# A change to a kernel

A Trainium2 kernel in raw Bass. Each change is traced through the code before it is run; then its result is given, and at the end why.

## The inputs

The reference program's inputs, by name, type and shape:

~~~text
L0_attn_x: float32 [8, 512, 128]
L0_attn_Wq: float32 [128, 128]
L0_attn_bq: float32 [128]
L0_attn_Wk: float32 [128, 128]
L0_attn_bk: float32 [128]
L0_attn_Wv: float32 [128, 128]
L0_attn_bv: float32 [128]
L0_attn_Wo: float32 [128, 128]
L0_attn_bo: float32 [128]
L0_ffn_gate_w: float32 [8, 128]
L0_ffn_gate_b: float32 [8]
L0_ffn_w1: float32 [8, 128, 176]
L0_ffn_b1: float32 [8, 176]
L0_ffn_w3: float32 [8, 128, 176]
L0_ffn_b3: float32 [8, 176]
L0_ffn_w2: float32 [8, 176, 128]
L0_ffn_b2: float32 [8, 128]
L0_ffn_sw1: float32 [128, 176]
L0_ffn_sb1: float32 [176]
L0_ffn_sw3: float32 [128, 176]
L0_ffn_sb3: float32 [176]
L0_ffn_sw2: float32 [176, 128]
L0_ffn_sb2: float32 [128]
L0_c: float32 [8, 128]
L0_wmod: float32 [128, 768]
~~~

## The kernel

This version passes the check below. Parts that the changes do not touch are left out, as marked.

~~~python
from contextlib import ExitStack
import concourse.bass as bass
from concourse import mybir
F32 = mybir.dt.float32
BF16 = mybir.dt.bfloat16
U32 = mybir.dt.uint32
ALU = mybir.AluOpType
ACT = mybir.ActivationFunctionType
AX_X = mybir.AxisListType.X
P = 128
B, N, D = 8, 512, 128
NH, DH, TOP = 16, 8, 32
NQ = N // P
E, HID = 8, 176
FT = -(-(E + 1) * HID // P)
SCALE = DH ** -0.5
EPS = 1e-5
MASKED = -1e30
TAKEN = -1e38
QH, QL = 4, P // 4
NG = NH // QH
STEPS = 4
TILES = tuple((15 - 2 * s, 14 - 2 * s, 2 * s + 1, 2 * s) for s in range(STEPS))
KEYS = tuple(tuple(QL * (j + 1) for j in step) for step in TILES)
AT = tuple(tuple(sum(n[:k]) for k in range(4)) for n in KEYS)
COLS = sum(KEYS[0])
NC_ = 3
CHUNK_OF = (0, 1, 2, 2)
PS_AT = tuple((0, 512, 1024, 1024 + n[2]) for n in KEYS)
BLOCKS = tuple(tuple(j // 4 + 1 for j in step) for step in TILES)
BLOCK_AT = tuple(tuple(sum(n[:k]) for k in range(4)) for n in BLOCKS)
NB = sum(BLOCKS[0])
BLOCK_CHUNKS = tuple(((0, n[0]), (n[0], n[0] + n[1]), (n[0] + n[1], NB)) for n in BLOCKS)
SEARCHED = (3, 4, 4, 4)
PAIRS = 8
ROUNDS = TOP // 8
def search_count(s, r, replaced, k):
    n = SEARCHED[s]
    return (0 if r == 0 else 4 + n + 2 * n * (r - 1)) + ((4 if r == 0 else n) if replaced else 0) + k + 1
SEARCH = tuple(search_count(s, ROUNDS - 1, True, SEARCHED[s] - 1) for s in range(STEPS))
def before(counts, G, s):
    if s < 0:
        G, s = G - 1, s + STEPS
    return sum(counts) * G + sum(counts[:s])
ROUTE = 12
WHOLE = 32
FIRST_FFN = 6
VALUES_FIRST = (3, 4, FIRST_FFN + 1)
LATE = FT - (NH - FIRST_FFN)
def run(*parts):
    for _ in zip(*parts, strict=True):
        pass
def after(eng, sem, value):
    if isinstance(value, int) and value <= 0:
        return
    eng.wait_ge(sem, value)
def apart(eng, sem, value):
    after(eng, sem, value)
    if not isinstance(value, int):
        eng.nop(nofuse=True)
def build_program(nc, x_d, weights, parts_d, out_d):
    ctx = ExitStack()
    with ctx:
        def sb(name, shape, dt=F32):
            return ctx.enter_context(nc.sbuf_tensor(name, shape, dt))
        def ps(name, shape):
            return ctx.enter_context(nc.psum_tensor(name, shape, F32))
        def sem(name):
            return ctx.enter_context(nc.semaphore(name))
        W = {}
        for name, ap in weights.items():
            W[name] = sb("w_" + name, list(ap.shape))
        ident = W["ident"]
        identb = sb("identb", [P, P], BF16)
        cmaskb = sb("cmaskb", [P, QL], BF16)
        c_tanh = sb("c_tanh", [P, B])
        c_half = sb("c_half", [P, B])
        c_silu = sb("c_silu", [P, B])
        mod = sb("mod", [P, 6, B])
        g_sign = sb("g_sign", [P, 2, B])
        g_neg = sb("g_neg", [P, 2, B])
        bo_all = sb("bo_all", [P, 1])
        ga_bo = sb("ga_bo", [P, B])
        minus_half = sb("minus_half", [P, NQ])
        xin = sb("xin", [P, NQ, D])
        xres = sb("xres", [P, NQ, D])
        stats = sb("stats", [P, 2, NQ, 6])
        meanvar = sb("meanvar", [P, 2, NQ, 2])
        veps = sb("veps", [P, 2, NQ])
        rstd = sb("rstd", [P, 2, NQ])
        mrs = sb("mrs", [P, 2, NQ])
        nmr = sb("nmr", [P, 2, NQ])
        xn1 = sb("xn1", [P, NQ, D])
        xn2 = sb("xn2", [P, NQ, D])
        hT = sb("hT", [P, N])
        KQ = sb("KQ", [P, 2, N])
        PART = sb("PART", [P, 2, 3, N], BF16)
        KS = sb("KS", [P, NH // 2, N], BF16)
        QS = sb("QS", [P, NH // 2, N], BF16)
        QB = sb("QB", [P, 2, 2, N // QL, P], BF16)
        VX = sb("VX", [P, NQ, NH, DH + 1])
        S = sb("S", [P, STEPS, COLS])
        WORK = sb("WORK", [P, STEPS, COLS])
        TOPV = sb("TOPV", [P, STEPS, 4, TOP])
        NMAX = sb("NMAX", [P, STEPS, 4])
        E1 = sb("E1", [P, STEPS, NB * P])
        PT = sb("PT", [P, NB * P])
        OW = QH * (DH + 1)
        ORAW = sb("ORAW", [P, 2, 4 * STEPS, OW])
        rsum = sb("rsum", [P, 4 * STEPS])
        rown = sb("rown", [P, 4 * STEPS, QH])
        osb = sb("osb", [P, 4 * STEPS, D])
        OT = sb("OT", [P, N])
        yT = sb("yT", [P, N])
        x2 = sb("x2", [P, NQ, D])
        h2T = sb("h2T", [P, N])
        rmax = sb("rmax", [P, NQ])
        rdif = sb("rdif", [P, NQ, E])
        rexp = sb("rexp", [P, NQ, E])
        rs = sb("rs", [P, NQ])
        rinv = sb("rinv", [P, NQ])
        rscore = sb("rscore", [P, NQ, E])
        rbias = sb("rbias", [P, NQ, E])
        rtop = sb("rtop", [P, NQ, 8])
        ridx = sb("ridx", [P, NQ, 8], U32)
        ridf = sb("ridf", [P, NQ, 2])
        rhit = sb("rhit", [P, 2, NQ, E])
        rw = sb("rw", [P, NQ, P])
        rhb = sb("rhb", [P, 2, NQ, E], BF16)
        rrem = sb("rrem", [P, NQ, E])
        rwT = sb("rwT", [WHOLE + E + 1, N])
        rwTb = sb("rwTb", [3 * (E + 1), N], BF16)
        selb = sb("selb", [3 * (E + 1), FT * P], BF16)
        fa = sb("fa", [P, 2, N])
        fc = sb("fc", [P, 2, N])
        ft = sb("ft", [P, 2, N])
        fr = sb("fr", [P, 2, N])
        fh = sb("fh", [P, 2, N])
        zT = sb("zT", [P, N])
        osum = sb("osum", [P, NQ, D])
        pS = ps("pS", [P, NC_ * 512])
        pT = ps("pT", [P, 512])
        F0 = ps("F0", [P, 512])
        F1 = ps("F1", [P, 512])
        pY = ps("pY", [P, 512])
        pO = ps("pO", [P, 512])
        names = """w_loaded ffn_loaded xin_loaded xres_loaded stored
            const_ready vx_ones rw_ready setup_act setup_dve setup_pe
            scores scopied nmax_done e1_done e2_done search p_done pt_full pt_evac pv_done o_evac zeroed spread
            k_full q_full k_evac q_evac k_split q_split split_k split_q parts_stored rsplit sel_ready v_full v_evac
            bn1 rstd1 ln1_done ln1T_full hT_done
            norm_done OT_full OT_evac wo_full yT_done att_full res_done bn2 rstd2 ln2_done ln2T_full h2T_done
# ... lines 153 to 158 left out
        TAIL = [(B - 2, t) for t in range(FT - LATE, FT)] + [(B - 1, t) for t in range(FT)]
# ... lines 160 to 163 left out
        def xrows(d, b):
            return d[bass.ds(b, 1), :, :].rearrange("o (q p) d -> p (o q) d", p=P)
        @block.sync
        def _(sp):
            def load_x(b):
                after(sp, s["ln1_done"], b)
                sp.dma_start(xin[:, :, :], xrows(x_d, b)).then_inc(s["xin_loaded"], 16)
            def load_xres(b):
                after(sp, s["res_done"], b)
                sp.dma_start(xres[:, :, :], xrows(x_d, b)).then_inc(s["xres_loaded"], 16)
            def store(b):
                sp.wait_ge(s["fin_done"], b + 1)
                sp.dma_start(xrows(out_d, b), osum[:, :, :]).then_inc(s["stored"], 16)
            def store_parts(bb):
                for hp in range(NH // 2):
                    after(sp, stacked[hp], 64 * bb)
                for side, split in enumerate(("k_split", "q_split")):
                    sp.wait_ge(s[split], bb + 1)
                    for a in range(3):
                        n = min(3, PAIRS - 3 * a)
                        src = PART[:, side, 0:n, :] if side == 0 else \
                            PART[:, side, a:a + 1, :].to_broadcast([P, n, N])
                        sp.dma_start(parts_d[side, 3 * a:3 * a + n, :, :].rearrange("t p n -> p t n"), src)\
                            .then_inc(s["parts_stored"], 16)
                apart(sp, s["parts_stored"], 96 * (bb + 1))
            def load_stacks(bb):
                for hp in range(NH // 2):
                    after(sp, s["scores"], NC_ * (NH * (bb - 1) + QH * (hp // 2) + STEPS))
                    for side, dst in enumerate((KS, QS)):
                        for e in range(2):
                            rows = DH * (2 * hp + e)
                            sp.dma_start(dst[64 * e:64 * e + 64, hp, :], parts_d[side, :, rows:rows + DH, :])\
                                .then_inc(stacked[hp], 16)
            def batch(b, old, next_x, prep):
                if old:
                    store(b - 2)
                load_xres(b)
                if next_x:
                    load_x(b + 2)
                if prep:
                    store_parts(b + 1)
                    load_stacks(b + 1)
# ... lines 206 to 214 left out
            for name in ffn_names[1:]:
                sp.dma_start(W[name][:, :], weights[name]).then_inc(s["ffn_loaded"], 16)
            batch(0, False, True, True)
            batch(1, False, True, True)
            with sp.Fori(2, B - 2) as b:
                batch(b, True, True, True)
            batch(B - 2, True, False, True)
            batch(B - 1, True, False, False)
            store(B - 2)
            store(B - 1)
# ... lines 225 to 227 left out
        def split(eng, bb, side):
            evac, step, done = (("k_evac", "split_k", "k_split"), ("q_evac", "split_q", "q_split"))[side]
            eng.wait_ge(s[evac], bb + 1)
            eng.tensor_tensor(KQ[:, side, :], KQ[:, side, :], PART[:, side, 0, :], ALU.subtract).then_inc(s[step], 1)
            apart(eng, s[step], 2 * bb + 1)
            eng.tensor_copy(PART[:, side, 1, :], KQ[:, side, :]).then_inc(s[step], 1)
            eng.wait_ge(s[step], 2 * bb + 2)
            eng.tensor_tensor(PART[:, side, 2, :], KQ[:, side, :], PART[:, side, 1, :], ALU.subtract)\
                .then_inc(s[done], 1)
        @block.gpsimd
        def _(pool):
# ... lines 239 to 251 left out
            def rsqrt(ln, bb):
                bn, step, done = (("bn1", "rsqrt1_step", "rstd1"), ("bn2", "rsqrt2_step", "rstd2"))[ln]
                apart(pool, s[bn], bb + 1)
                pool.tensor_scalar(veps[:, ln, :], meanvar[:, ln, :, 1], EPS, 1.0, ALU.add, ALU.mult).then_inc(s[step], 1)
                pool.wait_ge(s[step], 3 * bb + 1)
                pool.tensor_tensor(rstd[:, ln, :], veps[:, ln, :], minus_half[:, :], ALU.pow).then_inc(s[step], 1)
                pool.wait_ge(s[step], 3 * bb + 2)
                pool.tensor_tensor(mrs[:, ln, :], meanvar[:, ln, :, 0], rstd[:, ln, :], ALU.mult).then_inc(s[step], 1)
                apart(pool, s[step], 3 * bb + 3)
                pool.tensor_scalar(nmr[:, ln, :], mrs[:, ln, :], -1.0, 1.0, ALU.mult, ALU.mult).then_inc(s[done], 1)
            def neg_max(G, st):
                apart(pool, s["search"], before(SEARCH, G, st) + search_count(st, 0, False, 3))
                pool.tensor_scalar(NMAX[:, st, :], TOPV[:, st, :, 0], -SCALE, 1.0, ALU.mult,
                                   ALU.mult).then_inc(s["nmax_done"], 1)
            def normalise(b, g):
                G = NG * b + g
# ... lines 268 to 291 left out
            def keep_selected(G, st):
                for k in range(SEARCHED[st]):
                    n, at, to = KEYS[st][k], AT[st][k], P * BLOCK_AT[st][k]
                    pool.wait_ge(s["e2_done"], before(SEARCHED, G, st) + k + 1)
                    pool.tensor_tensor(E1[:, st, to:to + n], E1[:, st, to:to + n], WORK[:, st, at:at + n],
                                       ALU.subtract).then_inc(s["p_done"], 1)
            def linear_product(T, tp):
                pool.wait_ge(s["c_done"], T + 1)
                pool.tensor_tensor(fa[:, tp, :], fa[:, tp, :], fc[:, tp, :], ALU.mult).then_inc(s["u_done"], 1)
            def weigh(T, tp):
                apart(pool, s["t_done"], T + 1)
                pool.tensor_scalar(ft[:, tp, :], ft[:, tp, :], 1.0, 1.0, ALU.add, ALU.mult).then_inc(s["t1_done"], 1)
                pool.wait_ge(s["r_done"], T + 1)
                pool.tensor_tensor(fa[:, tp, :], fa[:, tp, :], fr[:, tp, :], ALU.mult).then_inc(s["v_done"], 1)
                pool.wait_ge(s["v_done"], T + 1)
                pool.tensor_tensor(fh[:, tp, :], fa[:, tp, :], ft[:, tp, :], ALU.mult).then_inc(s["h_done"], 1)
            def expert_tile(b, t):
                T = FT * b + t
                if t > 1:
                    weigh(T - 1, (t - 1) % 2)
                if t < FT:
                    linear_product(T, t % 2)
            def batch(b, prep, ffn, old):
                for h in range(NH):
                    g, st = h // STEPS, h % STEPS
                    G = NG * b + g
                    neg_max(G, st)
                    if prep and h == 1:
                        rsqrt(0, b + 1)
                    if prep and h == 5:
                        split(pool, b + 1, 0)
                    if ffn and h == 5:
                        rsqrt(1, b - 1)
                    if prep and h == 5:
                        split(pool, b + 1, 1)
                    if ffn and h == FIRST_FFN + 1:
                        split_weights(b - 1)
                    if ffn and h >= FIRST_FFN:
                        expert_tile(b - 1, h - FIRST_FFN)
                    elif old and h <= LATE:
                        expert_tile(b - 2, FT - LATE + h)
                    if st == 2 and g:
# ... lines 334 to 336 left out
                    keep_selected(G, st)
                    if ffn and h == FIRST_FFN + 1:
                        weigh(FT * (b - 1), 0)
                    if not ffn and h == NH // 2:
# ... lines 341 to 343 left out
            rsqrt(0, 0)
            batch(0, True, False, False)
            batch(1, True, True, False)
            with pool.Fori(2, B - 1) as b:
                batch(b, True, True, True)
            batch(B - 1, False, True, True)
            weigh(FT * (B - 1) - LATE - 1, (FT - LATE - 1) % 2)
            normalise(B - 1, NG - 1)
# ... lines 352 to 354 left out
        def _(dve):
            def step(b, g, st, between):
                G, n_search = NG * b + g, SEARCHED[st]
                H = STEPS * G + st
                start = before(SEARCH, G, st)
                for r in range(ROUNDS):
# ... lines 361 to 370 left out
                    for k in range(n_search):
                        n, at = KEYS[st][k], AT[st][k]
                        if r == 0 and k == 0:
                            apart(dve, s["p_done"], before(SEARCHED, G, st - 3))
                        apart(dve, s["search"], start + search_count(st, r, False, k))
                        dve.match_replace(out=WORK[:, st, at:at + n], in_to_replace=TOPV[:, st, k, 8 * r:8 * r + 8],
                                          in_values=src[:, st, at:at + n], imm_value=TAKEN).then_inc(s["search"], 1)
                    between(r)
            def statistics(ln, src, bb, done):
                step_sem = s["stat_step"] if ln == 0 else s["sub_step"]
                for q in range(NQ):
                    dve.bn_stats(stats[:, ln, q, :], src[:, q, :]).then_inc(step_sem, 1)
                for q in range(NQ):
                    apart(dve, step_sem, 4 * bb + q + 1)
                    last = dve.bn_aggr(meanvar[:, ln, q, :], stats[:, ln, q, :])
                last.then_inc(s[done], 1)
            def invert_sums(b, g):
                G = NG * b + g
                dve.wait_ge(s["o_evac"], STEPS * (G + 1))
                after(dve, s["norm_done"], G)
                dve.reciprocal(rsum[:, :], ORAW[:, g % 2, :, DH]).then_inc(s["rsum_done"], 1)
            def finish(fb, x2=x2):
                dve.wait_ge(s["zT_full"], fb + 1)
                after(dve, s["stored"], 16 * fb)
                dve.tensor_tensor(osum[:, :, :], x2[:, :, :], pY[:, :].rearrange("p (q d) -> p q d", q=NQ),
                                  ALU.add).then_inc(s["fin_done"], 1)
            def residual(b, x2=x2):
                dve.wait_ge(s["att_full"], b + 1)
                dve.wait_ge(s["xres_loaded"], 16 * (b + 1))
                if not (isinstance(b, int) and b == B - 1):
                    after(dve, s["fin_done"], b)
                dve.tensor_tensor(x2[:, :, :], xres[:, :, :], F0[:, :].rearrange("p (q d) -> p q d", q=NQ),
                                  ALU.add).then_inc(s["res_done"], 1)
                apart(dve, s["res_done"], b + 1)
                statistics(1, x2, b, "bn2")
            def logits_minus_max(b):
                logits = F1[:, 0:NQ * E].rearrange("p (q e) -> p q e", q=NQ)
                dve.wait_ge(s["log_full"], b + 1)
                dve.tensor_reduce(rmax[:, :], logits, AX_X, ALU.max).then_inc(s["route"], 1)
                dve.wait_ge(s["route"], ROUTE * b + 1)
                dve.tensor_tensor(rdif[:, :, :], logits, rmax[:, :].unsqueeze(2).to_broadcast([P, NQ, E]),
                                  ALU.subtract).then_inc(s["rsub_done"], 1)
            def routing(b):
                at = [ROUTE * b + 1]
                def link_step(ins):
                    ins.then_inc(s["route"], 1)
                    at[0] = at[0] + 1
                def settle():
                    apart(dve, s["route"], at[0])
# ... lines 420 to 452 left out
                dve.tensor_copy(rw[:, :, WHOLE:WHOLE + E], rdif[:, :, :]).then_inc(s["rw_done"], 1)
            def batch(b, prep, ffn, old):
                for h in range(NH):
                    g, st = h // STEPS, h % STEPS
                    def others(r):
                        if h == 0 and r == 3 and prep:
                            dve.wait_ge(s["xin_loaded"], 16 * (b + 2))
                            statistics(0, xin, b + 1, "bn1")
                        if h == 1 and r == 3 and ffn:
                            invert_sums(b - 1, NG - 1)
                        if st == 2 and r == 1 and g:
                            invert_sums(b, g - 1)
                        if h == 5 and r == 3 and old:
                            finish(b - 2)
                        if ffn:
# ... lines 468 to 475 left out
            def link(ins):
                at[0] += 1
                ins.then_inc(s["setup_dve"], 1)
                dve.wait_ge(s["setup_dve"], at[0])
# ... lines 480 to 500 left out
            split(dve, 0, 1)
            batch(0, True, False, False)
            batch(1, True, True, False)
            with dve.Fori(2, B - 1) as b:
                batch(b, True, True, True)
            batch(B - 1, False, True, True)
            def tail_product(n):
                dve.wait_ge(s["tail_up3"], n + 1)
                after(dve, s["tail_t"], n - 1)
                after(dve, s["tail_g"], n - 1)
                dve.wait_ge(s["tail_a"], n + 1)
                t = TAIL[n][1]
                dve.scalar_tensor_tensor(out=fc[:, n % 2, :], in0=up3_bank[n % 2], scalar=W["b3"][:, t:t + 1],
                                         in1=fa[:, n % 2, :], op0=ALU.add, op1=ALU.mult).then_inc(s["tail_u"], 1)
# ... lines 515 to 546 left out
        def _(act):
            def copy_scores(G, st):
                if st >= STEPS:
                    G, st = G + 1, st - STEPS
                H = STEPS * G + st
                for i in range(NC_):
                    act.wait_ge(s["scores"], NC_ * H + i + 1)
                    if i == 0:
                        after(act, s["search"], before(SEARCH, G - 1, st) + search_count(st, 0, True, SEARCHED[st] - 1))
                        after(act, s["e1_done"], 4 * (H - 3))
                    at, n = AT[st][i], COLS - AT[st][i] if i == 2 else KEYS[st][i]
                    act.activation(S[:, st, at:at + n], pS[:, 512 * i:512 * i + n], ACT.Copy).then_inc(s["scopied"], 1)
            def exp_all(G, st):
                H = STEPS * G + st
                act.wait_ge(s["nmax_done"], H + 1)
                after(act, s["pt_full"], NC_ * (H - 3))
                for k in range(4):
                    n, at, to = KEYS[st][k], AT[st][k], P * BLOCK_AT[st][k]
                    act.activation(E1[:, st, to:to + n], S[:, st, at:at + n], ACT.Exp,
                                   bias=NMAX[:, st, k:k + 1], scale=SCALE).then_inc(s["e1_done"], 1)
            def exp_rest(G, st):
                for k in range(SEARCHED[st]):
                    n, at = KEYS[st][k], AT[st][k]
                    act.wait_ge(s["search"], before(SEARCH, G, st) + search_count(st, ROUNDS - 1, True, k))
                    act.activation(WORK[:, st, at:at + n], WORK[:, st, at:at + n], ACT.Exp,
                                   bias=NMAX[:, st, k:k + 1], scale=SCALE).then_inc(s["e2_done"], 1)
            def evacuate_chunk(G, st, i):
                if st < 0:
                    G, st = G - 1, st + STEPS
                H = STEPS * G + st
                lo, hi = (P * n for n in BLOCK_CHUNKS[st][i])
                act.wait_ge(s["pt_full"], NC_ * H + i + 1)
                if i == 0:
                    after(act, s["pv_done"], H)
                act.activation(PT[:, lo:hi], pT[:, 0:hi - lo], ACT.Copy).then_inc(s["pt_evac"], 1)
            def spread(G, g, bb, st):
                for piece in ((0, 1), (2, 3), (), ())[st]:
                    p, e = piece // 2, piece % 2
                    own = QL * (2 * p + e)
                    if e == 0:
                        act.wait_ge(stacked[2 * g + p], 64 * (bb + 1))
                    after(act, s["scores"], NC_ * STEPS * (G - 1))
                    act.activation(QB[:, g % 2, p, :, own:own + QL],
                                   QS[:, 2 * g + p, :].rearrange("r (j c) -> r j c", c=QL), ACT.Copy,
                                   scale=W["rows"][:, e:e + 1]).then_inc(s["spread"], 1)
            def evacuate_outputs(G, g, st):
                if st < 0:
                    G, g, st = G - 1, g - 1, st + STEPS
                act.wait_ge(s["pv_done"], STEPS * G + st + 1)
                after(act, s["norm_done"], G - 1)
                act.activation(ORAW[:, g % 2, 4 * st:4 * st + 4, :], pO[:, 0:4 * OW].rearrange("p (k c) -> p k c", k=4),
                               ACT.Copy).then_inc(s["o_evac"], 1)
            def linear_1(T, t, tp):
                act.wait_ge(s["up1_full"], T + 1)
                act.activation(fa[:, tp, :], F0[:, :], ACT.Identity, bias=W["b1"][:, bass.ds(t, 1)])\
                    .then_inc(s["a_done"], 1)
            def linear_3(T, t, tp):
                act.wait_ge(s["up3_full"], T + 1)
                act.activation(fc[:, tp, :], F1[:, :], ACT.Identity, bias=W["b3"][:, bass.ds(t, 1)])\
                    .then_inc(s["c_done"], 1)
            def half_tanh(T, tp):
                act.wait_ge(s["u_done"], T + 1)
                act.activation(ft[:, tp, :], fa[:, tp, :], ACT.Tanh, scale=0.5).then_inc(s["t_done"], 1)
            def expert_weights(T, tp):
                act.wait_ge(s["gate_full"], T + 1)
                act.activation(fr[:, tp, :], F0[:, :], ACT.Copy).then_inc(s["r_done"], 1)
            def layer_norm(ln, src, dst, bb, rstd_sem, done):
                act.wait_ge(s[rstd_sem], bb + 1)
                for q in range(NQ):
                    ins = act.activation(dst[:, q, :], src[:, q, :], ACT.Identity, bias=nmr[:, ln, q:q + 1],
                                         scale=rstd[:, ln, q:q + 1])
                ins.then_inc(s[done], 1)
            def modulate_1(bb, bank):
                act.wait_ge(s["ln1T_full"], bb + 1)
                after(act, s["v_full"], bb)
                act.activation(hT[:, :], bank[:, :], ACT.Identity, bias=mod[:, 0, bass.ds(bb, 1)],
                               scale=mod[:, 1, bass.ds(bb, 1)]).then_inc(s["hT_done"], 1)
            def evacuate_kq(bb, side, bank):
                full, bias, done = (("k_full", "bk", "k_evac"), ("q_full", "bq", "q_evac"))[side]
                act.wait_ge(s[full], bb + 1)
                after(act, s["parts_stored"], 96 * bb)
                act.activation(KQ[:, side, :], bank[:, :], ACT.Identity, bias=W[bias][:, 0:1])
                act.activation(PART[:, side, 0, :], bank[:, :], ACT.Identity, bias=W[bias][:, 0:1])\
                    .then_inc(s[done], 1)
            def evacuate_v(bb):
                act.wait_ge(s["v_full"], bb + 1)
                after(act, s["pv_done"], NH * bb)
                act.activation(VX[:, :, :, 0:DH], F0[:, :].rearrange("p (q h d) -> p q h d", q=NQ, d=DH),
                               ACT.Copy).then_inc(s["v_evac"], 1)
            def evacuate_OT(b):
                act.wait_ge(s["OT_full"], b + 1)
                act.activation(OT[:, :], F1[:, :], ACT.Copy).then_inc(s["OT_evac"], 1)
            def gate_attention(b):
                act.wait_ge(s["wo_full"], b + 1)
                act.activation(yT[:, :], F1[:, :], ACT.Identity, bias=ga_bo[:, bass.ds(b, 1)],
                               scale=mod[:, 2, bass.ds(b, 1)]).then_inc(s["yT_done"], 1)
            def modulate_2(b):
                act.wait_ge(s["ln2T_full"], b + 1)
                act.activation(h2T[:, :], F0[:, :], ACT.Identity, bias=mod[:, 3, bass.ds(b, 1)],
                               scale=mod[:, 4, bass.ds(b, 1)]).then_inc(s["h2T_done"], 1)
            def router_exp(b):
                act.wait_ge(s["rsub_done"], b + 1)
                act.activation(rexp[:, :, :], rdif[:, :, :], ACT.Exp).then_inc(s["rexp_done"], 1)
            def route_rows(b):
                act.wait_ge(s["rwT_full"], b + 1)
                act.activation(rwTb[:, :], F0[0:3 * (E + 1), :], ACT.Copy)
                act.activation(rwT[WHOLE:WHOLE + E + 1, :], F0[WHOLE:WHOLE + E + 1, :], ACT.Copy)\
                    .then_inc(s["rwT_done"], 1)
            def gate_experts(b):
                act.wait_ge(s["y_full"], b + 1)
                act.activation(zT[:, :], pY[:, :], ACT.Copy, scale=mod[:, 5, bass.ds(b, 1)]).then_inc(s["z_done"], 1)
            def probs(G, g, st):
                for i in range(NC_):
                    evacuate_chunk(G, st, i)
                    yield
                evacuate_outputs(G, g, st)
                yield
            def expert_tile(b, t):
                T, tp = FT * b + t, t % 2
                if t > 1:
                    expert_weights(T - 1, 1 - tp)
                if t != 1:
                    yield
                if t < FT:
                    linear_1(T, t, tp)
                yield
                if t < FT:
                    linear_3(T, t, tp)
                yield
                if t == 0:
                    router_exp(b)
                if t == 1:
                    route_rows(b)
                    yield
                    expert_weights(T - 1, 1 - tp)
                if t < FT:
                    half_tanh(T, tp)
                yield
            def next_kq(bb, k_bank, q_bank):
                modulate_1(bb, q_bank)
                yield
                evacuate_kq(bb, 0, k_bank)
                yield
                evacuate_kq(bb, 1, q_bank)
                yield
                yield
            def attention_out(b):
                evacuate_OT(b)
                yield
                gate_attention(b)
                yield
                yield
                yield
            def norm_2(b, x2=x2):
                layer_norm(1, x2, xn2, b, "rstd2", "ln2_done")
                modulate_2(b)
            def experts_out(b):
                gate_experts(b)
                yield
                yield
                yield
                yield
            def search_exps(G, st):
                yield
                exp_all(G, st)
                yield
                yield
                yield
            def batch(b, prep, ffn, old):
                for h in range(NH):
                    g, st = h // STEPS, h % STEPS
                    G = NG * b + g
                    if h < NH - 2 or prep:
                        copy_scores(G, st + 2)
                    beside = []
                    if old and h <= LATE:
                        beside.append(expert_tile(b - 2, FT - LATE + h))
                    if prep and h == 3:
                        layer_norm(0, xin, xn1, b + 1, "rstd1", "ln1_done")
                    if ffn and h == 3:
                        beside.append(attention_out(b - 1))
                    if old and h == 4:
                        beside.append(experts_out(b - 2))
                    if prep and h == 4:
                        beside.append(next_kq(b + 1, F1, F1))
                    if ffn and h >= FIRST_FFN:
                        beside.append(expert_tile(b - 1, h - FIRST_FFN))
                    if h or ffn:
                        beside.insert(0 if h in VALUES_FIRST else len(beside), probs(G, g, st - 1))
                    beside.append(search_exps(G, st))
                    run(*beside)
                    if ffn and h == 5:
                        norm_2(b - 1)
                    if h == 0:
                        evacuate_v(b)
                    if g < NG - 1:
                        spread(G + 1, g + 1, b, st)
                    elif prep:
                        spread(G + 1, 0, b + 1, st)
                    exp_rest(G, st)
            for name in act_names:
                act.dma_start(W[name][:, :], weights[name]).then_inc(s["w_loaded"], 16)
            act.wait_ge(s["w_loaded"], n_attn_loads)
            act.activation(c_tanh[:, :], W["cT"][:, :], ACT.Tanh, scale=0.5).then_inc(s["setup_act"], 1)
            layer_norm(0, xin, xn1, 0, "rstd1", "ln1_done")
            act.wait_ge(s["setup_dve"], SETUP_DVE)
            modulate_1(0, F1)
            evacuate_kq(0, 0, F0)
            evacuate_kq(0, 1, F1)
            act.wait_ge(s["const_ready"], 5)
            for st in range(STEPS):
                spread(0, 0, 0, st)
            copy_scores(0, 0)
            copy_scores(0, 1)
            act.wait_ge(s["vx_ones"], 1)
            act.wait_ge(s["zeroed"], 1)
            batch(0, True, False, False)
            act.wait_ge(s["ffn_loaded"], n_ffn_loads)
            batch(1, True, True, False)
            with act.Fori(2, B - 1) as b:
                batch(b, True, True, True)
            batch(B - 1, False, True, True)
            def tail_linear(n):
                act.wait_ge(s["tail_up1"], n + 1)
                if n < 2:
                    act.wait_ge(s["h_done"], FT * (B - 1) - LATE - 1 + n)
                else:
                    act.wait_ge(s["tail_u"], n - 1)
                t = TAIL[n][1]
                act.activation(fa[:, n % 2, :], up1_bank[n % 2], ACT.Identity, bias=W["b1"][:, t:t + 1])\
                    .then_inc(s["tail_a"], 1)
            def tail_tanh(n):
                act.wait_ge(s["tail_u"], n + 1)
                after(act, s["tail_g"], n - 1)
                act.activation(ft[:, n % 2, :], fc[:, n % 2, :], ACT.Tanh, scale=0.5).then_inc(s["tail_t"], 1)
            expert_weights(FT * (B - 1) - LATE - 1, (FT - LATE - 1) % 2)
            run(probs(NG * B, 0, -1))
            tail_linear(0)
            tail_linear(1)
            tail_tanh(0)
            evacuate_OT(B - 1)
            tail_tanh(1)
            tail_linear(2)
            gate_attention(B - 1)
            tail_tanh(2)
            gate_experts(B - 2)
            act.wait_ge(s["tail_up3"], LATE)
            norm_2(B - 1, xin)
            router_exp(B - 1)
            tail_linear(LATE)
            tail_linear(LATE + 1)
            for n in range(LATE, len(TAIL)):
                tail_tanh(n)
                if n == LATE:
                    act.wait_ge(s["tail_gate"], LATE)
                    route_rows(B - 1)
                if n + 2 < len(TAIL):
                    tail_linear(n + 2)
            gate_experts(B - 1)
        @block.tensor
        def _(pe):
            def four_transposes(dst, src):
                for q in range(NQ):
                    ins = pe.transpose(dst[:, P * q:P * q + P], src[:, q, :] if len(src.shape) == 3
                                       else src[:, P * q:P * q + P], ident[:, :])
                return ins
            def scores(b, h):
                g, st = h // STEPS, h % STEPS
                G = NG * b + g
                H = STEPS * G + st
                if st == 0:
                    for p in range(2):
                        pe.wait_ge(stacked[2 * g + p], 64 * (b + 1))
                    pe.wait_ge(s["spread"], 4 * (G + 1))
                for k, j in enumerate(TILES[st]):
                    n, at = KEYS[st][k], PS_AT[st][k]
                    if k < 3:
                        after(pe, s["scopied"], NC_ * (H - 1) + CHUNK_OF[k] + 1)
                    for p in range(2):
                        pe.matmul(pS[:, at:at + n], QB[:, g % 2, p, j, :], KS[:, 2 * g + p, 0:n],
                                  start=p == 0, stop=False)
                    ins = pe.matmul(pS[:, at + n - QL:at + n], identb[:, :], cmaskb[:, :], start=False, stop=True)
                    if k != 2:
                        ins.then_inc(s["scores"], 1)
            def values(b, h):
                g, st = h // STEPS, h % STEPS
                G = NG * b + g
                H = STEPS * G + st
                def transposes(i):
                    lo, hi = BLOCK_CHUNKS[st][i]
                    pe.wait_ge(s["p_done"], before(SEARCHED, G, st) + (1, 2, SEARCHED[st])[i])
                    if i == 2 and SEARCHED[st] == 3:
                        pe.wait_ge(s["e1_done"], 4 * (H + 1))
                    after(pe, s["pt_evac"], NC_ * H + i)
                    for c in range(lo, hi):
                        ins = pe.transpose(pT[:, P * (c - lo):P * (c - lo) + P], E1[:, st, P * c:P * c + P], ident[:, :])
                    ins.then_inc(s["pt_full"], 1)
                def product(k):
                    pe.wait_ge(s["pt_evac"], NC_ * H + CHUNK_OF[k] + 1)
                    if k == 0:
                        pe.wait_ge(s["v_evac"], b + 1)
                        after(pe, s["o_evac"], H)
                    for kb in range(BLOCKS[st][k]):
                        at = P * (BLOCK_AT[st][k] + kb)
                        ins = pe.matmul(pO[:, OW * k:OW * k + OW], PT[:, at:at + P], VX[:, kb, QH * g:QH * g + QH, :],
                                        start=kb == 0, stop=kb == BLOCKS[st][k] - 1)
                    return ins
                transposes(0)
                yield
                transposes(1)
                product(0)
                yield
                transposes(2)
                product(1)
                yield
                product(2)
                product(3).then_inc(s["pv_done"], 1)
                yield
            def norm_1(bb):
                pe.wait_ge(s["ln1_done"], bb + 1)
                four_transposes(F1, xn1).then_inc(s["ln1T_full"], 1)
            def next_kq(bb, k_bank, q_bank):
                pe.wait_ge(s["hT_done"], bb + 1)
                if k_bank is F0:
                    pe.wait_ge(s["setup_dve"], SETUP_DVE)
                pe.matmul(k_bank[:, :], W["wkT"][:, :], hT[:, :], start=True, stop=True).then_inc(s["k_full"], 1)
                yield
                if k_bank is q_bank:
                    pe.wait_ge(s["k_evac"], bb + 1)
                pe.matmul(q_bank[:, :], W["wqT"][:, :], hT[:, :], start=True, stop=True).then_inc(s["q_full"], 1)
                yield
                yield
                yield
            def project_v(bb):
                for q in range(NQ):
                    ins = pe.matmul(F0[:, P * q:P * q + P], hT[:, P * q:P * q + P], W["wvT"][:, :], start=True, stop=True)
                ins.then_inc(s["v_full"], 1)
            def outputs_transposed(b):
                pe.wait_ge(s["norm_done"], NG * (b + 1))
                after(pe, s["c_done"], FT * b - (LATE if isinstance(b, int) and b == B - 1 else 0))
                for slot, j in enumerate(j for step in TILES for j in step):
                    ins = pe.matmul(F1[:, QL * j:QL * j + QL], osb[:, slot, :],
                                    W["ident32"][:, :], start=True, stop=True)
                ins.then_inc(s["OT_full"], 1)
            def attention_out(b):
                pe.wait_ge(s["OT_evac"], b + 1)
                pe.matmul(F1[:, :], W["woT"][:, :], OT[:, :], start=True, stop=True).then_inc(s["wo_full"], 1)
                yield
                pe.wait_ge(s["yT_done"], b + 1)
                after(pe, s["r_done"], FT * b - (LATE if isinstance(b, int) and b == B - 1 else 0))
                if not (isinstance(b, int) and b == B - 1):
                    pe.wait_ge(s["v_evac"], b + 2)
                four_transposes(F0, yT).then_inc(s["att_full"], 1)
                yield
                yield
                yield
            def norm_2_and_logits(b):
                pe.wait_ge(s["ln2_done"], b + 1)
                four_transposes(F0, xn2).then_inc(s["ln2T_full"], 1)
                pe.wait_ge(s["h2T_done"], b + 1)
                if not isinstance(b, int) or b < B - 2:
                    pe.wait_ge(s["q_evac"], b + 3)
                for q in range(NQ):
                    ins = pe.matmul(F1[:, E * q:E * q + E], h2T[:, P * q:P * q + P], W["gwT"][:, :], start=True, stop=True)
                ins.then_inc(s["log_full"], 1)
            def up1(T, t):
                pe.matmul(F0[:, :], W["w1"][:, P * t:P * t + P], h2T[:, :], start=True, stop=True)\
                    .then_inc(s["up1_full"], 1)
            def up3(T, t):
                pe.matmul(F1[:, :], W["w3"][:, P * t:P * t + P], h2T[:, :], start=True, stop=True)\
                    .then_inc(s["up3_full"], 1)
            def gate(T, t):
                pe.matmul(F0[:, :], selb[:, P * t:P * t + P], rwTb[:, :], start=True, stop=True)\
                    .then_inc(s["gate_full"], 1)
            def down(T, t, b):
                pe.wait_ge(s["h_done"], T + 1)
                if t == 0:
                    after(pe, s["fin_done"], b)
                pe.matmul(pY[:, :], W["w2"][:, P * t:P * t + P], fh[:, t % 2, :], start=t == 0, stop=False)\
                    .then_inc(s["w2_done"], 1)
            def expert_tile(b, t):
                T = FT * b + t
                if t:
                    pe.wait_ge(s["a_done"], T)
                if t > 1:
                    if t == 2:
                        pe.wait_ge(s["r_done"], T - 1)
                    gate(T - 1, t - 1)
                    down(T - 2, t - 2, b)
                if t != 1:
                    yield
                if t < FT:
                    if t > 1:
                        pe.wait_ge(s["r_done"], T)
                    up1(T, t)
                yield
                if t < FT:
                    if t:
                        pe.wait_ge(s["c_done"], T)
                    else:
                        pe.wait_ge(s["rsub_done"], b + 1)
                    up3(T, t)
                yield
                if t == 1:
                    pe.wait_ge(s["rsplit"], 6 * (b + 1))
                    pe.wait_ge(s["a_done"], T + 1)
                    four_transposes(F0, rw).then_inc(s["rwT_full"], 1)
                    yield
                    pe.wait_ge(s["rwT_done"], b + 1)
                    gate(T - 1, t - 1)
                yield
            def biases(b):
                pe.matmul(pY[:, :], W["b2"][WHOLE:WHOLE + E + 1, :], rwT[WHOLE:WHOLE + E + 1, :], start=False, stop=True).then_inc(s["y_full"], 1)
            def experts_out(b):
                yield
                pe.wait_ge(s["z_done"], b + 1)
                four_transposes(pY, zT).then_inc(s["zT_full"], 1)
                yield
                yield
                yield
            def batch(b, prep, ffn, old):
                for h in range(NH):
                    t = h - FIRST_FFN
                    if h < NH - 2:
                        scores(b, h + 2)
                    elif prep:
                        scores(b + 1, h + 2 - NH)
                    if ffn and h == 3:
                        outputs_transposed(b - 1)
                    if prep and h == 4:
                        if ffn:
                            pe.wait_ge(s["yT_done"], b)
                        norm_1(b + 1)
                    if old and h == 4:
                        down(FT * (b - 1) - 1, FT - 1, b - 2)
                        biases(b - 2)
                    beside = []
                    if old and h <= LATE:
                        if h == 1:
                            pe.wait_ge(s["v_evac"], b + 1)
                        beside.append(expert_tile(b - 2, FT - LATE + h))
                    if ffn and h == 3:
                        beside.append(attention_out(b - 1))
                    if old and h == 4:
                        beside.append(experts_out(b - 2))
                    if prep and h == 4:
                        beside.append(next_kq(b + 1, F1, F1))
                    if ffn and h >= FIRST_FFN:
                        beside.append(expert_tile(b - 1, h - FIRST_FFN))
                    if h or ffn:
                        beside.insert(0 if h in VALUES_FIRST else len(beside),
                                      values(b, h - 1) if h else values(b - 1, NH - 1))
                        run(*beside)
                    if ffn and h == 5:
                        norm_2_and_logits(b - 1)
                    if h == 0:
                        if old:
                            pe.wait_ge(s["a_done"], FT * (b - 1) - LATE + 1)
                        else:
                            pe.wait_ge(s["k_evac"], b + 1)
                        project_v(b)
            pe.wait_ge(s["w_loaded"], n_attn_loads)
            pe.wait_ge(s["setup_dve"], 2)
            for m in range(6):
                pe.matmul(F0[:, B * m:B * m + B], W["wmod"][:, D * m:D * m + D], c_silu[:, :], start=True, stop=True)
            pe.matmul(F0[:, 6 * B:6 * B + 1], W["woT"][:, :], W["bv"][:, :], start=True, stop=True)\
                .then_inc(s["setup_pe"], 1)
            norm_1(0)
            run(next_kq(0, F0, F1))
            pe.wait_ge(s["const_ready"], 7)
            scores(0, 0)
            scores(0, 1)
            batch(0, True, False, False)
            pe.wait_ge(s["ffn_loaded"], n_ffn_loads)
            pe.wait_ge(s["sel_ready"], 1)
            batch(1, True, True, False)
            with pe.Fori(2, B - 1) as b:
                batch(b, True, True, True)
            batch(B - 1, False, True, True)
            def tail_up(n):
                after(pe, s["tail_a"], n - 1)
                after(pe, s["tail_u"], n - 1)
                t = TAIL[n][1]
                pe.matmul(up1_bank[n % 2], W["w1"][:, P * t:P * t + P], h2T[:, :], start=True, stop=True)\
                    .then_inc(s["tail_up1"], 1)
                pe.matmul(up3_bank[n % 2], W["w3"][:, P * t:P * t + P], h2T[:, :], start=True, stop=True)\
                    .then_inc(s["tail_up3"], 1)
            def tail_gate(n):
                after(pe, s["tail_h"], n)
                t = TAIL[n][1]
                pe.matmul(pO[:, :], selb[:, P * t:P * t + P], rwTb[:, :], start=True, stop=True)\
                    .then_inc(s["tail_gate"], 1)
            def tail_down(n):
                pe.wait_ge(s["tail_h"], n + 1)
                b, t = TAIL[n]
                if t == 0:
                    pe.wait_ge(s["fin_done"], b)
                pe.matmul(pY[:, :], W["w2"][:, P * t:P * t + P], fh[:, n % 2, :], start=t == 0, stop=False)\
                    .then_inc(s["tail_down"], 1)
            T = FT * (B - 1) - LATE - 1
            pe.wait_ge(s["a_done"], T + 1)
            gate(T, FT - LATE - 1)
            down(T - 1, FT - LATE - 2, B - 2)
            run(values(B - 1, NH - 1))
            pe.wait_ge(s["scopied"], NC_ * NH * B)
            tail_up(0)
            pe.wait_ge(s["pt_evac"], NC_ * NH * B)
            tail_up(1)
            pe.wait_ge(s["o_evac"], NH * B)
            tail_gate(0)
            down(T, FT - LATE - 1, B - 2)
            outputs_transposed(B - 1)
            tail_down(0)
            tail_gate(1)
            attention = attention_out(B - 1)
            next(attention)
            tail_up(2)
            tail_down(1)
            tail_gate(2)
            next(attention)
            tail_down(2)
            biases(B - 2)
            norm_2_and_logits(B - 1)
            run(experts_out(B - 2))
            tail_up(LATE)
            tail_up(LATE + 1)
            pe.wait_ge(s["rsplit"], 6 * B)
            four_transposes(F0, rw).then_inc(s["rwT_full"], 1)
            pe.wait_ge(s["rwT_done"], B)
            for n in range(LATE, len(TAIL)):
                tail_gate(n)
                if n + 2 < len(TAIL):
                    tail_up(n + 2)
                tail_down(n)
            biases(B - 1)
            run(experts_out(B - 1))
SETUP_DVE = 17
_INS = ["L0_attn_x", "L0_c", "L0_wmod"]
def kernel(**inputs):
    import numpy as np
    import concourse.bacc as bacc
    from concourse.bass_utils import run_bass_kernel_spmd as run
    a = {k: np.asarray(v) for k, v in inputs.items()}
    def col(v):
        return v.reshape(P, 1)
    def hidden(w, sw):
        w = np.concatenate([w, sw[None]], 0).transpose(1, 0, 2).reshape(D, (E + 1) * HID)
        return np.pad(w, ((0, 0), (0, FT * P - w.shape[1])))
    def hidden_col(bv, sbv):
        v = np.concatenate([bv, sbv[None]], 0).reshape(-1)
        return np.pad(v, (0, FT * P - v.size)).reshape(FT, P).T
    w2 = np.concatenate([a["L0_ffn_w2"], a["L0_ffn_sw2"][None]], 0).reshape((E + 1) * HID, D)
    w2 = np.pad(w2, ((0, FT * P - w2.shape[0]), (0, 0))).reshape(FT, P, D).transpose(1, 0, 2).reshape(P, FT * D)
    sel = np.zeros((E + 1, FT * P), np.float32)
    for e in range(E + 1):
        sel[e, e * HID:(e + 1) * HID] = 0.5
    b2 = np.concatenate([a["L0_ffn_b2"], a["L0_ffn_sb2"][None]], 0)
    w = {
        "cT": a["L0_c"].T, "wmod": a["L0_wmod"], "ident": np.eye(P, dtype=np.float32),
        "cmask": np.tile(np.triu(np.full((QL, QL), MASKED, np.float32), 1), (QH, 1)),
        "rows": np.repeat(np.eye(2, dtype=np.float32), P // 2, 0), "own": np.repeat(np.eye(QH, dtype=np.float32), QL, 0),
        "ident32": np.tile(np.eye(QL, dtype=np.float32), (QH, 1)),
        "wqT": a["L0_attn_Wq"].T, "wkT": a["L0_attn_Wk"].T, "wvT": a["L0_attn_Wv"].T, "woT": a["L0_attn_Wo"].T,
        "bq": col(a["L0_attn_bq"]), "bk": col(a["L0_attn_bk"]), "bv": col(a["L0_attn_bv"]), "bo": col(a["L0_attn_bo"]),
        "gwT": a["L0_ffn_gate_w"].T, "gb": np.tile(a["L0_ffn_gate_b"][None], (P, 1)),
        "iota": np.tile(np.arange(E, dtype=np.float32)[None], (P, 1)),
        "w1": hidden(a["L0_ffn_w1"], a["L0_ffn_sw1"]), "w3": hidden(a["L0_ffn_w3"], a["L0_ffn_sw3"]), "w2": w2,
        "b1": hidden_col(a["L0_ffn_b1"], a["L0_ffn_sb1"]), "b3": hidden_col(a["L0_ffn_b3"], a["L0_ffn_sb3"]),
        "b2": np.pad(b2, ((WHOLE, 0), (0, 0))), "sel": np.tile(sel, (3, 1)),
    }
    nc = bacc.Bacc("TRN2", target_bir_lowering=False, num_devices=1)
    arrays = {"in_x": np.ascontiguousarray(a["L0_attn_x"])}
    x_d = nc.dram_tensor("in_x", [B, N, D], F32, kind="ExternalInput").ap()
    w_d = {}
    for name, v in w.items():
        arrays["in_" + name] = np.ascontiguousarray(v)
        w_d[name] = nc.dram_tensor("in_" + name, list(v.shape), F32, kind="ExternalInput").ap()
    out_d = nc.dram_tensor("out", [B, N, D], F32, kind="ExternalOutput").ap()
    parts_d = nc.dram_tensor("parts", [2, PAIRS, P, N], BF16, kind="Internal").ap()
    build_program(nc, x_d, w_d, parts_d, out_d)
    r = run(nc, [arrays], core_ids=[0])
    return r.results[0]["out"]
~~~

## The check

Each version is built for the chip and then run in the instruction-level simulator with its race detector on. The run must end, and the outputs must be finite and agree with the reference within bounds. A version can fail by a data race, a semaphore race, a deadlock, NaN or inf, wrong values, a read of memory that it has not written, or a refusal by the build. The simulator fills memory that was never written with NaN and refuses most reads of bytes that still belong to an earlier tile.

## Change 1, to the kernel above

~~~diff
--- before.py
+++ after.py
@@ -725,14 +725,14 @@
                         layer_norm(0, xin, xn1, b + 1, "rstd1", "ln1_done")
                     if ffn and h == 3:
                         beside.append(attention_out(b - 1))
-                    if old and h == 4:
-                        beside.append(experts_out(b - 2))
-                    if prep and h == 4:
-                        beside.append(next_kq(b + 1, F1, F1))
                     if ffn and h >= FIRST_FFN:
                         beside.append(expert_tile(b - 1, h - FIRST_FFN))
                     if h or ffn:
                         beside.insert(0 if h in VALUES_FIRST else len(beside), probs(G, g, st - 1))
+                    if prep and h == 4:
+                        beside.insert(0, next_kq(b + 1, F1, F1))
+                    if old and h == 4:
+                        beside.append(experts_out(b - 2))
                     beside.append(search_exps(G, st))
                     run(*beside)
                     if ffn and h == 5:
@@ -932,6 +932,7 @@
                     if t == 2:
                         pe.wait_ge(s["r_done"], T - 1)
                     gate(T - 1, t - 1)
+                if t > 2:
                     down(T - 2, t - 2, b)
                 if t != 1:
                     yield
@@ -954,10 +955,15 @@
                     yield
                     pe.wait_ge(s["rwT_done"], b + 1)
                     gate(T - 1, t - 1)
+                if t == 2:
+                    down(T - 2, t - 2, b)
                 yield
             def biases(b):
                 pe.matmul(pY[:, :], W["b2"][WHOLE:WHOLE + E + 1, :], rwT[WHOLE:WHOLE + E + 1, :], start=False, stop=True).then_inc(s["y_full"], 1)
-            def experts_out(b):
+            def experts_out(b, last):
+                if last:
+                    down(FT * b + FT - 1, FT - 1, b)
+                biases(b)
                 yield
                 pe.wait_ge(s["z_done"], b + 1)
                 four_transposes(pY, zT).then_inc(s["zT_full"], 1)
@@ -977,9 +983,6 @@
                         if ffn:
                             pe.wait_ge(s["yT_done"], b)
                         norm_1(b + 1)
-                    if old and h == 4:
-                        down(FT * (b - 1) - 1, FT - 1, b - 2)
-                        biases(b - 2)
                     beside = []
                     if old and h <= LATE:
                         if h == 1:
@@ -987,10 +990,10 @@
                         beside.append(expert_tile(b - 2, FT - LATE + h))
                     if ffn and h == 3:
                         beside.append(attention_out(b - 1))
-                    if old and h == 4:
-                        beside.append(experts_out(b - 2))
                     if prep and h == 4:
                         beside.append(next_kq(b + 1, F1, F1))
+                    if old and h == 4:
+                        beside.append(experts_out(b - 2, True))
                     if ffn and h >= FIRST_FFN:
                         beside.append(expert_tile(b - 1, h - FIRST_FFN))
                     if h or ffn:
@@ -1065,9 +1068,10 @@
             tail_gate(2)
             next(attention)
             tail_down(2)
-            biases(B - 2)
+            out = experts_out(B - 2, False)
+            next(out)
             norm_2_and_logits(B - 1)
-            run(experts_out(B - 2))
+            next(out)
             tail_up(LATE)
             tail_up(LATE + 1)
             pe.wait_ge(s["rsplit"], 6 * B)
@@ -1078,8 +1082,7 @@
                 if n + 2 < len(TAIL):
                     tail_up(n + 2)
                 tail_down(n)
-            biases(B - 1)
-            run(experts_out(B - 1))
+            run(experts_out(B - 1, False))
 SETUP_DVE = 17
 _INS = ["L0_attn_x", "L0_c", "L0_wmod"]
 def kernel(**inputs):
~~~

### Trace

1. The diff, in order.
 - ACT `batch`: at h = 4, `next_kq` is inserted at index 0 and `experts_out` appended after `probs`. Touches F1, hT, KQ, PART, pY, zT; semaphores `ln1T_full`, `hT_done`, `k_evac`, `q_evac`, `y_full`, `z_done`.
 - PE `expert_tile`: `down(T - 2, ...)` stays at the head for t > 2. For t = 2 it moves to just before the last yield. Touches pY, fh, `h_done`, `fin_done`, `w2_done`.
 - PE `experts_out(b, last)`: now holds `down` for tile 12 and `biases`.
 - PE `batch`: the separate `down`/`biases` block at h = 4 goes, and `experts_out(b - 2, True)` comes after `next_kq`.
 - PE tail: `biases(B - 2)` becomes the first `next(out)`, and the rest follows `norm_2_and_logits`. The final `biases(B - 1)` is inside `experts_out(B - 1, False)`.

2. Constants. (E+1)*HID = 1584, so FT = 13. LATE = 13 - (16 - 6) = 3. Old tiles t = 10..13 run at h = 0..3, new tiles t = 0..9 at h = 6..15. At h = 4 no `expert_tile` runs, so ACT's list is next_kq, probs, experts_out, search_exps (4 is in VALUES_FIRST, so probs went to 0 before next_kq). PE's list is values, next_kq, experts_out.

3. Does `run` with `strict=True` still see equal lengths? PE `experts_out` yields four times: after biases, after the transposes, and twice more. PE `expert_tile` for t = 2 yields at head, after up1, after up3 and at the end, with `down` before the fourth. For t = 1 the four are after up1, up3, rwT transposes, and the end. The ACT generators are unedited. Lengths hold at four.

4. Deadlock at h = 4, steady batch b. PE runs scores(b, 6), waits `yT_done`, then `norm_1(b+1)`, incrementing `ln1T_full`.
 - Round 0 PE: transposes(0) waits `p_done` for head 3 (Pool `keep_selected`, fed by ACT `exp_rest` at h = 3) and earlier `pt_evac`. Then next_kq waits `hT_done` and writes F1; then down(12) waits `h_done`; then biases gives `y_full`.
 - Round 0 ACT: modulate_1 needs `ln1T_full`, issued by PE before its rounds, and `v_full`, from h = 0 of this batch. evacuate_chunk 0 needs `pt_full`, from PE's transposes(0). gate_experts needs `y_full`.
 - PE's wait for `hT_done` is answered by ACT's first entry, ahead of anything ACT awaits from PE round 0. Could gate_experts block something PE needs for `y_full`? In round 0, before biases, PE needs the `p_done` and earlier `pt_evac` of transposes(0), hT_done and h_done; all precede gate_experts.

5. `h_done` for tile 12: the wait is T+1 = 13(b-2)+13. Pool reaches `weigh(T - 1)` at h = 3 with t = 13. It needs `r_done` for tile 12 from ACT `expert_weights` at h = 3, which needs PE's gate(12) at h = 3. All lie before h = 4. The argument `FT * b + FT - 1` with b-2 gives 13(b-1)-1, the old value.

6. Round 1. ACT evacuate_kq(k) waits `k_full` (PE round 0) and `parts_stored` 96*(b+1), from the previous store. Then chunk 1 waits PE's transposes(1), which waits `pt_evac` for chunk 0 (ACT round 0). PE q matmul waits `k_evac`, ACT's first entry this round. PE then waits `z_done`, from ACT round 0. Rounds 2 and 3 of ACT evacuate q (`q_full`, PE round 1) and chunk 2 or outputs. No cycle appears.

7. Does earlier modulate_1 overwrite hT or read a busy F1? hT's last readers are the previous q/k matmuls and project_v; ACT's `v_full` wait covers project_v, issued after them, and the Trainium skill states that matmuls complete in program order. F1 was read by gate_attention, covered by PE's `yT_done` wait before norm_1; the next F1 write waits `hT_done`. KQ and PART stay covered by `parts_stored`, which follows both split sequences. No new overlap.

8. pY at h = 4: down(12) and biases accumulate on PE in order; ACT reads after `y_full`; the transposes back into pY wait `z_done`; DVE `finish` waits `zT_full`. The bank × quadrant collision warned of by the Trainium skill needs an unguarded pair, and each handover has a semaphore. zT's earlier PE readers precede biases on PE, so `y_full` covers ACT's overwrite. rwT is rewritten at h = 7 by route_rows after `rwT_full`, issued after biases.

9. The moved down(0), at h = 8 round 3 instead of round 0. Could its operand fh[0] be overwritten first? The next fh[0] write is weigh of tile 2, at Pool t = 3. It waits `r_done` for tile 2, which follows gate(2) at PE t = 3. down(0) is still before gate(2) on PE, so gate(2)'s completion implies down(0)'s. The write of fh[1] for tile 1 does not touch fh[0].

10. Accumulation order for pY: down(0) has `start=True`, and down(1) is at the head of t = 3, later. No other pY matmul is between. A t = 2 down occurs exactly once; t = 3..13 keep theirs at the head. down(0) waits `h_done` 13(b-1)+1, given by Pool's `weigh(FT * (b - 1), 0)` at h = 7, and `fin_done`, given by finish(b-2) at h = 5. Putting it later removes a stall and adds no reverse dependency: ACT's printed code never waits on `w2_done`. Any wait on that semaphore in the left-out lines is not visible.

11. Where down(12) of the old batch moves a little later, is fh[0] safe? Tile 0 of the next batch writes it at Pool h = 7 after `r_done`, requiring PE gate(0) at h = 7. Safe.

12. Edges. b = 0, 1: old is False, so experts_out is absent; next_kq at index 0 still meets PE's norm_1. For b = 0 the `k_evac` path is unchanged. b = 7: prep False, so PE has values then experts_out(5, True), and ACT probs then experts_out; y_full follows transposes(0), matching ACT. The `run` stays within `h or ffn`, true at h = 4.

13. Tail. tail_down(0..2) covers tiles 10..12 of batch 6, so `last=False` is right. `next(out)` does biases(6) at the same point; norm_2_and_logits(7) follows; the second `next(out)` waits `z_done` and transposes, stopping at its second yield. Its unused yields emit nothing. The last `run(experts_out(B - 1, False))` emits biases(7) then transposes after `z_done` 8. Issue sequence is identical to before.

14. New neighbours. On PE, down's waits follow a k matmul or a product; the two waits for t = 0 are an existing pair. No new operand, shape or buffer appears, so nothing new meets a build rule.

15. Weighing: no fault followed. The riskiest change is the fh[0] read by the delayed down(0), closed by `gate(T - 1, t - 1)` at t = 3 standing behind it on PE. The second is the round 0 chain hT_done to y_full at h = 4, closed by `beside.insert(0, next_kq(b + 1, F1, F1))` on ACT. The forecast is a pass, with the left-out lines as residual risk.

Verdict before the run: it passes the check (chance of passing: 88 in 100).

### Result

The version failed with a data race.

~~~text
RaceCondition: Single-core race (core 0)
WRITE(fa) without proper synchronization with prior op READ(fa) which is Pool instruction #180, but this WRITE is only synchronized with Pool instructions through #174.
Prior Instruction I-762 :  PL TensorTensor wait:S[s_v_done]>=1 out=[dt.float32@fh_set:[[1024, 128], [1, 512]]] in=[dt.float32@fa_set:[[1024, 128], [1, 512]], dt.float32@ft_set:[[1024, 128], [1, 512]]] op=AluOpType.mult  update:S[s_h_done]++1
Current Instruction I-8996 : ACT Activation wait:S[s_up1_full]>=3 out=[dt.float32@fa_set:[[1024, 128], [1, 512]]] in=[dt.float32@F0_set:[[512, 128], [1, 512]], dt.float32@w_b1_set+2:[[13, 128], [1, 1]], 1, 0] func=ActivationFunctionType.Identity  update:S[s_a_done]++1
~~~

## Trying a fix

Pool instruction #180 is the `fh` product of `weigh` for tile 0, reading `fa[:, 0, :]` and incrementing `h_done`. The current instruction is ACT's `linear_1` for tile 2: `up1_full` >= 3, bias column 2, same half of `fa`. It is ordered only through Pool #174. Before the change, `down(T - 2, t - 2, b)` waited for `h_done` at the head of PE's t = 2, ahead of `up1`, so `up1_full` also vouched for Pool's read. The line `if t > 2:` with the late `if t == 2:` call puts that wait after `up1`. A repair must order `h_done` >= T - 1 before tile 2's write. A wait on ACT does so and leaves PE's delayed `down` alone. Later tiles keep `down` ahead of `up1`; the tail waits explicitly.

~~~diff
--- before.py
+++ after.py
@@ -669,4 +669,6 @@
                     yield
                 if t < FT:
+                    if t == 2:
+                        act.wait_ge(s["h_done"], T - 1)
                     linear_1(T, t, tp)
                 yield
~~~

At h = 8 ACT waits for Pool's last read of `fa` half 0 before overwriting it; the later `ft` and `fr` writes of that half stand behind the same wait. Pool's `weigh` at h = 7 needs only `exp_rest`, `half_tanh` and `expert_weights` work that ACT issued earlier, so no cycle forms. No count changes. The remaining risk is the reordered h = 4 work from batch 2 on, which the first failure came too early to exercise, and the left-out lines. Chance of passing: 88 in 100.

The patched version passed the check.

The patch cures the fault: the run confirms ACT's wait on `h_done`, with PE's late `down` kept, though not on a chip. ACT's queued work behind `linear_1`, such as `evacuate_chunk`, now waits too. A wait before `up1` on PE would also do, holding PE instead. The forecast's "needs only" is false: at h = 7 Pool's `linear_product(T, t % 2)` also needs `c_done` from `linear_3`, which ACT likewise issued earlier. `weigh` also stands behind `neg_max`, which waits for DVE's `search`, and behind `split_weights`, whose lines are left out; for the latter the run shows that no cycle forms.

## Why change 1 failed

The rule comes from the code and the message: an engine's overwrite of a buffer that another engine reads needs a wait chain from that read. Before the change that chain ran from Pool's `weigh` through PE's `down` and `up1` to ACT's `linear_1`. The Trainium skill says the engines synchronise only through semaphores, so a chip could lose tile 0's `fa` too; no chip run shows it.

The trace in hindsight. Step 10 fell short: "Putting it later removes a stall and adds no reverse dependency". The stall was itself the ordering. Steps 9 to 11 tested only `fh` and pY, the memory that `down` touches, and looked at waits on `w2_done`. None asked what the wait for `h_done` inside `down` protected in the instructions after it.

The printed code showed it. `weigh` reads `fa[:, tp, :]` up to the increment of `h_done`, and `linear_1` overwrites that slot behind nothing but `up1_full`. For t > 2 the head `down` still stood ahead of `up1`; t = 2 lost it.

Step 15 then closed the "riskiest change" on `fh[0]`, which was indeed safe. The checks of the h = 4 reorder, the list lengths and the tail hold against the printed code, and the patched version keeps those edits. One detail in step 14 is false without consequence: at b = 7 `prep` is False, so `down` at h = 4 follows the transposes of `transposes(0)`, not a k matmul or a product.

To carry over. When an instruction with a wait is moved later on its queue, list every instruction it used to precede, and check which reads or writes relied on the moved wait, in those instructions themselves or on another engine through a semaphore that they increment.
